# A change to a kernel

A Trainium2 kernel in raw Bass. Each change is traced through the code before it is run; then its result is given, and at the end why.

## The inputs

From the reference program:

~~~python
kernel_name = 'mk_decoder_preln_d2_seqx_r4_3fa9d4'
~~~

The reference program's inputs, by name, type and shape:

~~~text
x: float32 [32, 100, 256]
ctx_512: float32 [32, 361, 128]
L0_attn_Wq: float32 [16, 256, 64]
L0_attn_Wk: float32 [16, 256, 64]
L0_attn_Wv: float32 [16, 256, 64]
L0_attn_Wo: float32 [16, 64, 256]
L0_attn_bq: float32 [16, 64]
L0_attn_bk: float32 [16, 64]
L0_attn_bv: float32 [16, 64]
L0_attn_bo: float32 [256]
L0_xattn_Wq: float32 [256, 256]
L0_xattn_Wkv: float32 [512, 128]
L0_xattn_Wo: float32 [256, 256]
L0_ffn_gate_w: float32 [256, 8]
L0_ffn_Wg: float32 [8, 256, 704]
L0_ffn_Wu: float32 [8, 256, 704]
L0_ffn_Wd: float32 [8, 704, 256]
L0_ffn_Sg: float32 [256, 352]
L0_ffn_Su: float32 [256, 352]
L0_ffn_Sd: float32 [352, 256]
L1_attn_W1: float32 [256, 768]
L1_attn_b1: float32 [768]
L1_attn_W2: float32 [256, 256]
L1_attn_b2: float32 [256]
L1_xattn_Wq: float32 [256, 1024]
L1_xattn_Wk: float32 [128, 1024]
L1_xattn_Wv: float32 [128, 1024]
L1_xattn_Wo: float32 [1024, 256]
L1_xattn_bo: float32 [256]
L1_ffn_gate_weight: float32 [64, 256]
L1_ffn_e_bias: float32 [64]
L1_ffn_w1: float32 [64, 128, 256]
L1_ffn_w2: float32 [64, 256, 128]
L1_ffn_w3: float32 [64, 128, 256]
L1_ffn_shared_gate: float32 [256, 256]
L1_ffn_shared_up: float32 [256, 256]
L1_ffn_shared_down: float32 [256, 256]
~~~

## The kernel

This version passes the check below. Parts that the changes do not touch are left out, as marked.

~~~python
from contextlib import ExitStack
import concourse.bass as bass
from concourse import mybir
F32 = mybir.dt.float32
I32 = mybir.dt.int32
U32 = mybir.dt.uint32
ALU = mybir.AluOpType
ACT = mybir.ActivationFunctionType
AX = mybir.AxisListType
B, S, D = 32, 100, 256
KC = D // 128
H = 16
CTX, CTXD = 361, 128
EPS = 1e-5
MASKED = -100000.0
class Shared:
    def __init__(self, nc, sem):
        self.nc, self.sem = nc, sem
class Banks:
    def __init__(self, k, first, n):
        self.PS, self.first, self.n, self.uses = k.PS, first, n, k.uses
        self.filled, self.moved = k.filled[first:first + n], k.moved[first:first + n]
    def plan(self, names):
        self.bank = {name: n % self.n for n, name in enumerate(names)}
        self.order = {name: n // self.n for n, name in enumerate(names)}
        self.per = [len(range(b, len(names), self.n)) for b in range(self.n)]
        assert len(self.bank) == len(names)
        self.base = self.uses[self.first:self.first + self.n]
        return self
    def done(self, turns):
        for b in range(self.n):
            self.uses[self.first + b] += turns * self.per[b]
    def at(self, name, p, *shape):
        n = 1
        for q in shape:
            n *= q
        flat = self.PS[0:p, self.first + self.bank[name], 0:n]
        if len(shape) == 2:
            return flat.rearrange("p (a b) -> p a b", a=shape[0])
        if len(shape) == 3:
            return flat.rearrange("p (a b c) -> p a b c", a=shape[0], b=shape[1])
        return flat
    def before(self, name, i):
        b = self.bank[name]
        return i * self.per[b] + (self.base[b] + self.order[name])
    def wait_free(self, pe, name, i, *moved):
        last = {self.bank[name]: self.order[name]}
        for m in moved:
            b = self.bank[m]
            last[b] = max(last.get(b, 0), self.order[m] + 1)
        for b, n in last.items():
            pe.wait_ge(self.moved[b], i * self.per[b] + (self.base[b] + n + 1))
    def fill_done(self, ins, name):
        ins.then_inc(self.filled[self.bank[name]], 1)
    def wait_full(self, eng, name, i):
        eng.wait_ge(self.filled[self.bank[name]], self.before(name, i) + 1)
    def move_done(self, ins, name):
        ins.then_inc(self.moved[self.bank[name]], 1)
    def wait_moved(self, eng, i, *names):
        last = {}
        for m in names:
# ... lines 62 to 67 stand in the diff
    step.wait(dve, i)
    dve.sem_inc(ln.passed, 1)
    for u in range(len(xs)):
        step.done(dve.bn_aggr(ln.mv[:, u, :], ln.stats[:, u, :]))
    step.wait(dve, i)
    dve.tensor_scalar(ln.var[:], ln.mv[:, :, 1], EPS, None, ALU.add).then_inc(ln.var_ready, 1)
    dve.wait_ge(ln.rstd_ready, t + 1)
    if stored is not None:
        dve.wait_ge(stored, t * 16)
    for u, x in enumerate(xs):
        dve.tensor_scalar(ln.xn[:, u, :], x, ln.mv[:, u, 0:1], ln.rstd[:, u:u + 1],
                          ALU.subtract, ALU.mult).then_inc(ln.xn_ready, 1)
LN_STEPS = 4
def layer_norm_rstd(pool, ln, t):
    pool.wait_ge(ln.var_ready, t + 1)
    pool.tensor_tensor(ln.rstd[:], ln.var[:], ln.half[:], ALU.pow).then_inc(ln.rstd_ready, 1)
class NormOfAll:
    GROUP = 17
    def __init__(self, k, sb, name):
        self.k, self.turns = k, (B + 2) // self.GROUP
        self.stats, self.mv = sb(name + "_stats", [S, self.GROUP, 6]), sb(name + "_mv", [S, self.GROUP, 2])
        self.mean, self.var = sb(name + "_mean", [S, B + 2]), sb(name + "_var", [S, B + 2])
        self.rstd, self.half = sb(name + "_rstd", [S, B + 2]), sb(name + "_half", [S, B + 2])
        self.xn = sb(name + "_xn", [S, 2, D])
        self.var_ready, self.rstd_ready = k.sem(name + "_var_ready"), k.sem(name + "_rstd_ready")
        self.xn_ready, self.passed = k.sem(name + "_xn_ready"), k.sem(name + "_wait_passed")
        self.step = Chain(k.sem(name + "_step"), 2 * self.GROUP + 2)
    def find(self, dve):
        X, step = self.k.X, self.step
        assert self.turns * self.GROUP == B + 2
        with dve.Fori(0, self.turns) as t:
            for n in range(self.GROUP):
                step.done(dve.bn_stats(self.stats[:, n, :], X[:, self.GROUP * t + n, :]))
            step.wait(dve, t)
            dve.sem_inc(self.passed, 1)
            for n in range(self.GROUP):
                step.done(dve.bn_aggr(self.mv[:, n, :], self.stats[:, n, :]))
            step.wait(dve, t)
            dve.sem_inc(self.passed, 1)
# ... lines 107 to 109 left out
            step.wait(dve, t)
        dve.sem_inc(self.var_ready, 1)
        dve.wait_ge(self.rstd_ready, 2)
    def root(self, pool):
        pool.memset(self.half[:], -0.5).then_inc(self.rstd_ready, 1)
        pool.wait_ge(self.rstd_ready, 1)
        pool.wait_ge(self.var_ready, 1)
        pool.tensor_tensor(self.rstd[:], self.var[:], self.half[:], ALU.pow).then_inc(self.rstd_ready, 1)
    def apply(self, dve, t, stored=None):
        if stored is not None:
            dve.wait_ge(stored, t * 16)
            dve.sem_inc(self.passed, 1)
        for u in range(2):
            at = 2 * t + u
            dve.tensor_scalar(self.xn[:, u, :], self.k.X[:, at, :], self.mean[:, bass.ds(at, 1)],
                              self.rstd[:, bass.ds(at, 1)], ALU.subtract, ALU.mult).then_inc(self.xn_ready, 1)
class Chain:
    def __init__(self, sem, per):
        self.sem, self.per, self.n = sem, per, 0
    def done(self, ins):
        self.n += 1
        ins.then_inc(self.sem, 1)
    def wait(self, eng, i):
        eng.wait_ge(self.sem, i * self.per + self.n)
    def link(self, eng, i, ins):
        self.done(ins)
        self.wait(eng, i)
    def end(self):
        assert self.n == self.per, (self.n, self.per)
class Norm:
    def __init__(self, sb, sem, name, half):
        self.half = half
        self.stats, self.mv = sb(name + "_stats", [S, 2, 6]), sb(name + "_mv", [S, 2, 2])
        self.var, self.rstd = sb(name + "_var", [S, 2]), sb(name + "_rstd", [S, 2])
        self.xn = sb(name + "_xn", [S, 2, D])
        self.var_ready, self.rstd_ready = sem(name + "_var_ready"), sem(name + "_rstd_ready")
        self.xn_ready, self.passed = sem(name + "_xn_ready"), sem(name + "_wait_passed")
def turn_norm(pe, k, ln, xb, t):
    xb.wait_free(pe, "xT", t)
    pe.wait_ge(ln.xn_ready, t * 2 + 2)
# ... lines 150 to 154 left out
def self_attention(k, w):
    nc, X = k.nc, k.X
    A = 64
    T = H * A // 128
    TURNS = B // 2
    GH = 4
    G = H // GH
    with ExitStack() as ctx:
        def sb(name, shape):
            return ctx.enter_context(nc.sbuf_tensor(name, shape, F32))
        sem = k.sem
        wq, wk, wv = (sb(n, [128, KC, H * A]) for n in ("a_wq", "a_wk", "a_wv"))
        wo = sb("a_wo", [128, T, D])
        bq, bk = sb("a_bq", [128, T]), sb("a_bk", [128, T])
        bv, bo = sb("a_bv", [S, H, A]), sb("a_bo", [S, D])
        ln = Norm(sb, sem, "a", k.half)
        xT = sb("a_xT", [128, KC, 2, S])
        qT = sb("a_qT", [128, T, 2 * S])
# ... lines 173 to 176 left out
        pT = sb("a_pT", [S, 2, G, GH, S])
        den = sb("a_den", [S, 2, G, GH])
        o = sb("a_o", [S, 2, H * A])
        oT = sb("a_oT", [128, 2, T, S])
        loaded, prepared = sem("a_loaded"), sem("a_prepared")
        shifted, exped, bq_scaled = sem("a_shifted"), sem("a_exped"), sem("a_bq_scaled")
        chain = Chain(sem("a_dve_step"), LN_STEPS + 2 + 4 * G)
# ... lines 184 to 195 left out
        bank = banks.at
# ... lines 197 to 210 left out
            def _(pool):
                pool.memset(v[:, :, :, A:A + 1], 1.0).then_inc(prepared, 1)
                pool.wait_ge(prepared, 1)
                pool.memset(kT[:], 0.0).then_inc(prepared, 1)
                layer_norm_rstd(pool, ln, 0)
                with pool.Fori(0, TURNS) as i:
                    layer_norm_rstd(pool, ln, i + 1)
# ... lines 218 to 378 left out
def cross_attention(k, w, name, A, scale):
    nc, X = k.nc, k.X
    HT = 128 // A
    T = H // HT
    TURNS = B // 2
    KEYS, CH = 121, 3
    HG = 4 if A == 64 else H
    VB = min(H * A, 512)
    NP, NT = 6, 4
    with ExitStack() as ctx:
        def sb(n, shape):
            return ctx.enter_context(nc.sbuf_tensor(f"{name}_{n}", shape, F32))
        def sem(n):
            return k.sem(f"{name}_{n}")
        FOLD = A == 64
        if FOLD:
            wqT, wkT = sb("wqT", [128, T, D]), sb("wkT", [128, T, 128])
            wqk = sb("wqk", [128, KC, H, 128])
        else:
            wq, wk = sb("wq", [128, KC, T * 128]), sb("wk", [128, T * 128])
        wv, wo = sb("wv", [128, H * A]), sb("wo", [128, T, D])
        bo = sb("bo", [S, D])
        ln = Norm(lambda n, shape: ctx.enter_context(nc.sbuf_tensor(n, shape, F32)), k.sem, name, k.half)
        xT = sb("xT", [128, KC, 2, S])
        cT = sb("cT", [128, 2, KEYS * CH])
        qT = sb("qT", [128, T, HT, 2 * S])
# ... lines 405 to 407 left out
        nmx = sb("nmx", [S, 2, H])
        p = sb("p", [S, NP, KEYS * CH])
        pT = sb("pT", [KEYS, NT, CH, S])
        den = sb("den", [S, 2, H])
        o = sb("o", [S, 2, H, A])
        oT = sb("oT", [128, 2, T, S])
        loaded, prepared, ctx_loaded = sem("loaded"), sem("prepared"), sem("ctx_loaded")
        max_ready = sem("max_ready")
# ... lines 416 to 429 left out
        folds = [(c, g) for c in range(KC) for g in range(H // 4)] if FOLD else []
        folding = Banks(k, 0, 5).plan([f"w{c}{g}" for c, g in folds])
# ... lines 432 to 437 left out
        ob = Banks(k, 5, 2).plan([f"o{u}.{g}" for u in range(2) for g in range(H // HG)])
        xb = Banks(k, 7, 1).plan(["xT"])
        bank = banks.at
        on_act = [n for n in range(2 * H) if n % 2]
        chain = Chain(sem("dve_step"), LN_STEPS + 2 * H // HG + (2 if w["bo"] is not None else 0))
        with nc.Block() as block:
# ... lines 444 to 558 left out
            def _(act):
                def move_norm(t):
                    xb.wait_full(act, "xT", t)
# ... lines 562 to 565 left out
                for c, g in folds:
                    folding.wait_full(act, f"w{c}{g}", 0)
                    to = wqk[:, c].rearrange("p (t r) n -> p t r n", r=HT)[:, g // HT * 4:g // HT * 4 + 4, g % HT, :]
# ... lines 569 to 571 left out
                act.wait_ge(prepared, PREPARED)
                with act.Fori(0, TURNS) as i:
# ... lines 574 to 579 left out
                    for kind, u, h in steps:
                        name, n = f"{kind}{u}.{h}", u * H + h
                        if kind == "s":
                            act.wait_ge(max_ready, i * (2 * H) + (n + 1))
                            banks.move_done(act.activation(p[:, n % NP, 0:CTX], bank(name, S, CTX), ACT.Exp,
                                                           bias=nmx[:, u, h:h + 1]), name)
# ... lines 586 to 592 left out
            def _(dve):
                first = Chain(sem("dve_first"), LN_STEPS)
                layer_norm(dve, ln, first, 0, 0, [X[:, u, :] for u in range(2)])
                if w["bo"] is not None:
                    dve.wait_ge(loaded, LOADED)
                dve.wait_ge(prepared, PREPARED)
                with dve.Fori(0, TURNS) as i:
# ... lines 600 to 613 left out
                    for u in range(2):
                        for c in range(CH):
                            for n in range(H * A // VB):
# ... lines 617 to 619 left out
                                banks.move_done(dve.tensor_copy(v[:, u, c, hs, 0:A],
                                                                bank(name, KEYS, VB // A, A)), name)
                    for kind, u, h in steps:
                        name, n = f"{kind}{u}.{h}", u * H + h
                        if kind == "s":
                            banks.wait_full(dve, name, i)
                            dve.tensor_reduce(nmx[:, u, h:h + 1], bank(name, S, CTX), AX.X, ALU.max,
                                              negate=True).then_inc(max_ready, 1)
                        elif kind == "p" and n not in on_act:
                            banks.wait_full(dve, name, i)
                            banks.move_done(dve.tensor_copy(pT[:, n % NT], bank(name, KEYS, CH, S)), name)
                        elif kind == "o" and h % HG == HG - 1:
                            g = h // HG
                            ob.wait_full(dve, f"o{u}.{g}", i)
                            ps = ob.at(f"o{u}.{g}", S, HG, A + 1)
                            hs = slice(g * HG, (g + 1) * HG)
                            chain.link(dve, i, dve.reciprocal(den[:, u, hs], ps[:, :, A]))
                            ob.move_done(dve.tensor_tensor(
                                o[:, u, hs, :], ps[:, :, 0:A], den[:, u, hs].unsqueeze(2).broadcast_to([S, HG, A]),
                                ALU.mult), f"o{u}.{g}")
                        elif kind == "t" and u == 0 and h == 0:
                            layer_norm(dve, ln, chain, i + 1, i, [X[:, 2 * i + 2 + b, :] for b in range(2)])
                        elif kind == "y":
                            banks.wait_full(dve, name, i)
                            banks.move_done(dve.tensor_tensor(X[:, 2 * i + u, :], X[:, 2 * i + u, :],
                                                              bank(name, S, D), ALU.add), name)
                    chain.end()
# ... lines 647 to 652 stand in the diff
    T = H // HT
    TURNS = B // 2
    with ExitStack() as ctx:
        def sb(n, shape):
            return ctx.enter_context(nc.sbuf_tensor(n, shape, F32))
        sem = k.sem
        wq, wk = sb("d_wq", [128, KC, T * 128]), sb("d_wk", [128, KC, T * 128])
        wv, wo = sb("d_wv", [128, KC, D]), sb("d_wo", [128, KC, D])
        bq, bk = sb("d_bq", [128, T]), sb("d_bk", [128, T])
        bv, bo = sb("d_bv", [S, D]), sb("d_bo", [S, D])
        ln = Norm(sb, sem, "d", k.half)
        xT = sb("d_xT", [128, KC, 2, S])
        qT, kT = sb("d_qT", [128, T, HT, 2 * S]), sb("d_kT", [128, T, 2 * S])
        v = sb("d_v", [S, 2, D])
        sT = sb("d_sT", [S, 2, H, S])
        o = sb("d_o", [S, 2, D])
        oT = sb("d_oT", [128, 2, KC, S])
        loaded = sem("d_loaded")
        chain = Chain(sem("d_dve_step"), LN_STEPS + 2)
        banks, xb = Banks(k, 0, 7), Banks(k, 7, 1).plan(["xT"])
        banks.plan(["q0", "k0", "v0", "v1"] + [f"s{u}{r}" for u in range(2) for r in range(H // GH)]
                   + ["o0", "o1", "t0", "t1", "y0", "y1"])
        bank = banks.at
        with nc.Block() as block:
            @block.sync
            def _(sp):
                for t, src in ((wq, w["Wq"]), (wk, w["Wk"]), (wv, w["Wv"]), (wo, w["Wo"])):
                    sp.dma_start(t[:], src.rearrange("(c p) n -> p c n", p=128)).then_inc(loaded, 16)
                for t, src in ((bq, w["bq"]), (bk, w["bk"])):
                    sp.dma_start(t[:], src).then_inc(loaded, 16)
                for t, src in ((bv, w["bv"]), (bo, w["bo"])):
                    sp.dma_start(t[:], src.partition_broadcast(S)).then_inc(loaded, 16)
            LOADED = 8 * 16
            @block.gpsimd
            def _(pool):
                layer_norm_rstd(pool, ln, 0)
                with pool.Fori(0, TURNS) as i:
                    layer_norm_rstd(pool, ln, i + 1)
            @block.tensor
            def _(pe):
                pe.wait_ge(loaded, LOADED)
                turn_norm(pe, k, ln, xb, 0)
                with pe.Fori(0, TURNS) as i:
                    xb.wait_moved(pe, i, "xT")
# ... lines 697 to 793 left out
    def __init__(self, sb):
        self.above, self.equal = sb("above", [S, 2, 8, 8]), sb("equal", [S, 2, 8, 8])
        self.rank, self.sel = sb("rank", [S, 2, 8]), sb("sel", [S, 2, 8])
# ... lines 797 to 808 left out
    def __init__(self, k, name, places, x_rows):
        self.places, self.x_rows = places, x_rows
        self.xn = k.nc.dram_tensor(name + "_xn_rows", (B * S, D), F32).ap()
        self.table = k.nc.dram_tensor(name + "_table", (places, 2), I32).ap()
TILES = 2 * B * S // 128 + 7
SLOTS = TILES + 3
NO_TOKEN = 1 << 20
DROPPED = 32768.0
def route(k, w, name, E, xall, dispatch, shared=None):
    nc, X = k.nc, k.X
    TURNS = B // 2
    GROUPS, TOP, CAP, FACTOR = 8, 8, 256, 2.5
    with ExitStack() as ctx:
        def sb(n, shape):
            return ctx.enter_context(nc.sbuf_tensor(f"{name}_{n}", shape, F32))
        def sem(n):
            return k.sem(f"{name}_{n}")
        gate = sb("gate", [128, KC, E])
        ln = NormOfAll(k, lambda n, shape: ctx.enter_context(nc.sbuf_tensor(n, shape, F32)), name)
        xT = sb("xT", [128, KC, 2, S])
# ... lines 829 to 832 left out
        loaded, act_asked, act_done = sem("loaded"), sem("act_asked"), sem("act_done")
        before = sb("before", [S, 2, E])
# ... lines 835 to 859 left out
            passed, started = sem("passed"), sem("started")
# ... lines 861 to 876 left out
        chain = Chain(sem("dve_step"), steps)
# ... lines 878 to 991 left out
                first = Chain(sem("dve_first"), 1)
# ... lines 993 to 999 left out
                    def link(ins):
                        chain.link(dve, i, ins)
# ... lines 1002 to 1133 left out
def shared_expert(k, w, name, width, xall, beside=None):
    nc, X = k.nc, k.X
    IT = -(-width // 128)
    I = IT * 128
    NB = 4
    TURNS = B // NB
    with ExitStack() as ctx:
        def sb(n, shape):
            return ctx.enter_context(nc.sbuf_tensor(f"{name}_{n}", shape, F32))
        wg, wu, wd = sb("wg", [128, KC, I]), sb("wu", [128, KC, I]), sb("wd", [128, IT, D])
        gated, h = sb("gated", [128, IT, NB * S]), sb("h", [128, IT, NB * S])
        loaded = k.sem(f"{name}_loaded")
# ... lines 1146 to 1149 left out
            def _(sp):
                sp.dma_start(wg[:], w["G"].rearrange("(c p) n -> p c n", p=128)).then_inc(loaded, 16)
                sp.dma_start(wu[:], w["U"].rearrange("(c p) n -> p c n", p=128)).then_inc(loaded, 16)
                sp.dma_start(wd[:], w["D"].rearrange("(t p) n -> p t n", p=128)).then_inc(loaded, 16)
                if beside is not None:
                    beside.sync(sp)
            @block.gpsimd
            def _(pool):
                if beside is not None:
                    beside.gpsimd(pool)
# ... lines 1160 to 1180 left out
            def _(act):
                with act.Fori(0, TURNS) as j:
                    for t in range(IT):
                        banks.wait_full(act, f"g{t}", j)
                        banks.move_done(act.activation(gated[:, t, :], banks.at(f"g{t}", 128, NB * S), ACT.Silu),
                                        f"g{t}")
# ... lines 1187 to 1200 left out
class Sending:
    NB = 4
    def __init__(self, k, sb, name, dispatch, wgu, w, gu_loaded):
        self.dispatch, self.wgu, self.w, self.gu_loaded = dispatch, wgu, w, gu_loaded
        self.rows_now = sb(name + "_rows_now", [S, self.NB, 2], I32)
        self.entries_now = sb(name + "_entries_now", [S, self.NB, 2, 2], F32)
        self.ready, self.sent, self.started = (k.sem(f"{name}_{n}") for n in ("ready", "sent", "started"))
# ... lines 1208 to 1213 left out
    def gpsimd(self, pool):
        NB = self.NB
# ... lines 1216 to 1235 left out
    nc, X = k.nc, k.X
    TURNS = TILES + 1
# ... lines 1238 to 1242 left out
        def sb(n, shape, dt=F32):
            return ctx.enter_context(nc.sbuf_tensor(f"{name}_{n}", shape, dt))
        def sem(n):
            return k.sem(f"{name}_{n}")
# ... lines 1247 to 1251 left out
        xg, xT = sb("xg", [128, 2, D]), sb("xT", [128, KC, 128])
# ... lines 1253 to 1321 left out
                def turn_x(t, v, gathers):
                    xb.wait_free(pe, "x", t)
                    pe.wait_ge(gathered[v], gathers * 16)
                    for c in range(KC):
                        last = pe.transpose(xb.at("x", 128, KC, 128)[:, c, :], xg[:, v, c * 128:(c + 1) * 128],
                                            k.ident[:])
                    xb.fill_done(last, "x")
# ... lines 1329 to 1368 left out
                def move_x(t):
                    xb.wait_full(act, "x", t)
                    xb.move_done(act.activation(xT[:], xb.at("x", 128, KC, 128), ACT.Copy), "x")
# ... lines 1372 to 1411 left out
def gathered_experts(k, w, name, dispatch):
    nc, X = k.nc, k.X
    Q = 4
    E = 64
    TURNS = E // Q
    NW = 2 * KC * 128 + D
    with ExitStack() as ctx:
        def sb(n, shape, dt=F32):
            return ctx.enter_context(nc.sbuf_tensor(f"{name}_{n}", shape, dt))
        def sem(n):
            return k.sem(f"{name}_{n}")
# ... lines 1423 to 1426 left out
        xT = sb("xT", [128, Q, KC, 256])
# ... lines 1428 to 1437 left out
        ident = k.ident
# ... lines 1439 to 1467 left out
                def add(i, q):
                    banks.wait_moved(pool, i, f"y{q}")
                    pool.sem_inc(started, 1)
                    for half in range(2):
                        pool.indirect_dma_start(
                            out=dispatch.x_rows, in_=y[:, q, half, :], in_offset=None,
                            out_offset=bass.IndirectOffsetOnAxis(ap=y_token_now[:, q, half:half + 1].bitcast(U32), axis=0),
                            bounds_check=B * S - 1, oob_is_err=False, compute_op=ALU.add).then_inc(added[q], 16)
# ... lines 1476 to 1530 left out
            def _(act):
                with act.Fori(0, TURNS) as i:
                    for q in range(Q):
                        banks.wait_full(act, f"x{q}", i)
                        banks.move_done(act.activation(xT[:, q], banks.at(f"x{q}", 128, KC, 256), ACT.Copy), f"x{q}")
                    for q in range(Q):
                        banks.wait_full(act, f"g{q}", i)
                        act.activation(gated[:, q, :], banks.at(f"g{q}", 128, 2, 256)[:, 0, :], ACT.Silu)\
                           .then_inc(silu_done, 1)
# ... lines 1540 to 1556 left out
def layer0_mixture(k, gate, shared, routed):
    nc = k.nc
    with ExitStack() as stage:
        def sb(n, shape, dt=F32):
            return stage.enter_context(nc.sbuf_tensor(n, shape, dt))
# ... lines 1562 to 1566 left out
        with ExitStack() as with_x:
            wgu = with_x.enter_context(nc.sbuf_tensor("c_wgu", [128, 8, 2, KC, 704], F32))
            with nc.sbuf_tensor("c_xall", [128, KC, B + 2, S], F32) as xall:
                route(k, gate, "c_gate", 8, xall, d)
                with ExitStack() as small:
                    def sb2(n, shape, dt=F32):
                        return small.enter_context(nc.sbuf_tensor(n, shape, dt))
# ... lines 1574 to 1580 left out
def decoder(nc, w, x, ctx_T, out):
    with ExitStack() as ctx:
        def sem(name):
            return ctx.enter_context(nc.semaphore(name))
        k = Shared(nc, sem)
        k.X = ctx.enter_context(nc.sbuf_tensor("X", [S, B + 2, D], F32))
        k.ident = ctx.enter_context(nc.sbuf_tensor("ident", [128, 128], F32))
        k.causal = ctx.enter_context(nc.sbuf_tensor("causal", [S, S], F32))
        k.PS = ctx.enter_context(nc.psum_tensor("PS", [128, 8, 512], F32))
        k.filled, k.moved = [sem(f"bank{b}_filled") for b in range(8)], [sem(f"bank{b}_moved") for b in range(8)]
        k.uses = [0] * 8
# ... lines 1592 to 1597 left out
        k.half = ctx.enter_context(nc.sbuf_tensor("minus_half", [S, 2], F32))
        x_loaded, made = sem("x_loaded"), sem("constants_made")
        k.x, k.x_rest_loaded = x, sem("x_rest_loaded")
        with nc.Block() as block:
            @block.sync
            def _(sp):
                sp.dma_start(k.X[:, 0:2], k.x[0:2].rearrange("b s d -> s b d")).then_inc(x_loaded, 16)
                sp.wait_ge(x_loaded, 16)
            @block.gpsimd
            def _(pool):
                for moved in k.moved:
                    pool.sem_inc(moved, 1)
                pool.memset(k.X[:, B:B + 2], 0.0).then_inc(made, 1)
                pool.memset(k.half[:], -0.5).then_inc(made, 1)
                pool.memset(k.ident[:], 0.0).then_inc(made, 1)
                pool.memset(k.causal[:], 3.0e38).then_inc(made, 1)
                for t in (k.keep, k.earlier, k.ones, k.ahead):
                    pool.memset(t[:], 1.0).then_inc(made, 1)
                pool.wait_ge(made, 8)
                pool.memset(k.one_rows[:], 1.0).then_inc(made, 1)
                pool.memset(k.quarter_rows[:], 16 ** -0.5).then_inc(made, 1)
                pool.wait_ge(made, 10)
                for n, t in enumerate((k.one_rows, k.quarter_rows)):
                    pool.affine_select(out=t[:], in_=t[:], compare_op=ALU.is_ge, fill=0.0,
                                       base=0, pattern=[[-16, 8]], channel_multiplier=1).then_inc(made, 1)
                    pool.wait_ge(made, 11 + 2 * n)
                    pool.affine_select(out=t[:], in_=t[:], compare_op=ALU.is_ge, fill=0.0,
                                       base=15, pattern=[[16, 8]], channel_multiplier=-1).then_inc(made, 1)
                pool.affine_select(out=k.keep[:], in_=k.keep[:], compare_op=ALU.is_ge, fill=0.0,
                                   base=0, pattern=[[1, S]], channel_multiplier=-1).then_inc(made, 1)
                pool.affine_select(out=k.earlier[:], in_=k.earlier[:], compare_op=ALU.is_gt, fill=0.0,
                                   base=0, pattern=[[1, S]], channel_multiplier=-1).then_inc(made, 1)
                pool.affine_select(out=k.ahead[:], in_=k.ahead[:], compare_op=ALU.is_gt, fill=0.0,
                                   base=0, pattern=[[1, 8], [-1, 8]], channel_multiplier=0).then_inc(made, 1)
                pool.affine_select(out=k.ident[:], in_=k.ident[:], compare_op=ALU.not_equal, fill=1.0,
                                   base=0, pattern=[[-1, 128]], channel_multiplier=1).then_inc(made, 1)
                pool.affine_select(out=k.causal[:], in_=k.causal[:], compare_op=ALU.is_ge, fill=MASKED,
                                   base=0, pattern=[[-1, S]], channel_multiplier=1).then_inc(made, 1)
                pool.wait_ge(made, 19)
        k.ctx_T = ctx_T
        self_attention(k, w["L0_attn"])
# ... lines 1639 to 1645 stand in the diff
    import concourse.bacc as bacc
    from concourse.bass_utils import run_bass_kernel_spmd
    nc = bacc.Bacc("TRN2", target_bir_lowering=False, num_devices=1)
    arrays, w = {}, {}
    def give(name, a):
        a = np.ascontiguousarray(a)
        arrays["in_" + name] = a
        return nc.dram_tensor("in_" + name, a.shape, mybir.dt.from_np(a.dtype), kind="ExternalInput").ap()
    def heads_last(a):
        return np.transpose(a, (1, 0, 2)).reshape(a.shape[1], -1)
    def rows(a):
        return a.reshape(-1, 128).T
    I = {n: np.asarray(a) for n, a in inputs.items()}
    x = give("x", I["x"])
    ctx_T = give("ctx_T", np.pad(np.transpose(I["ctx_512"], (0, 2, 1)), ((0, 0), (0, 0), (0, 2))))
    w["L0_attn"] = dict(
        Wq=give("a_Wq", heads_last(I["L0_attn_Wq"])), Wk=give("a_Wk", heads_last(I["L0_attn_Wk"])),
        Wv=give("a_Wv", heads_last(I["L0_attn_Wv"])), Wo=give("a_Wo", I["L0_attn_Wo"].reshape(H * 64, D)),
        bq=give("a_bq", rows(I["L0_attn_bq"])), bk=give("a_bk", rows(I["L0_attn_bk"])),
        bv=give("a_bv", I["L0_attn_bv"].reshape(-1)), bo=give("a_bo", I["L0_attn_bo"]))
    w["L0_xattn"] = dict(
        Wq=give("b_Wq", I["L0_xattn_Wq"].T), Wk=give("b_Wk", I["L0_xattn_Wkv"][0:D].T),
        Wv=give("b_Wv", I["L0_xattn_Wkv"][D:2 * D].T), Wo=give("b_Wo", I["L0_xattn_Wo"].T), bo=None)
    w["L1_xattn"] = dict(
        bo=give("e_bo", I["L1_xattn_bo"]),
        WqT=give("e_WqT", I["L1_xattn_Wq"].T), WkT=give("e_WkT", I["L1_xattn_Wk"].T),
        Wv=give("e_Wv", I["L1_xattn_Wv"]), Wo=give("e_Wo", I["L1_xattn_Wo"]))
    def columns(a, n):
        return np.pad(a, [(0, 0)] * (a.ndim - 1) + [(0, n - a.shape[-1])])
# ... lines 1675 to 1677 left out
    w["L1_attn"] = dict(
        Wk=give("d_Wk", W1[:, 0:D]), Wq=give("d_Wq", W1[:, D:2 * D]),
        Wv=give("d_Wv", W1[:, 2 * D:]), Wo=give("d_Wo", I["L1_attn_W2"]),
# ... lines 1681 to 1683 left out
    w["L0_experts"] = dict(
        G=give("c_G", I["L0_ffn_Wg"]), U=give("c_U", I["L0_ffn_Wu"]),
        D=give("c_D", turned(columns(turned(I["L0_ffn_Wd"]), 768))))
    w["L0_shared"] = dict(
        G=give("c_SG", columns(I["L0_ffn_Sg"], 384)), U=give("c_SU", columns(I["L0_ffn_Su"], 384)),
        D=give("c_SD", turned(columns(turned(I["L0_ffn_Sd"]), 384))))
# ... lines 1690 to 1694 left out
    w["L1_shared"] = dict(
        G=give("f_SG", I["L1_ffn_shared_gate"].T), U=give("f_SU", I["L1_ffn_shared_up"].T),
        D=give("f_SD", I["L1_ffn_shared_down"].T))
# ... lines 1698 to 1701 left out
~~~

## The check

Each version is built for the chip and then run in the instruction-level simulator with its race detector on. The run must end, and the outputs must be finite and agree with the reference within bounds. A version can fail by a data race, a semaphore race, a deadlock, NaN or inf, wrong values, a read of memory that it has not written, or a refusal by the build. The simulator fills memory that was never written with NaN and refuses most reads of bytes that still belong to an earlier tile.

## Change 1, to the kernel above

~~~diff
--- before.py
+++ after.py
@@ -62,6 +62,60 @@
             last[self.bank[m]] = max(last.get(self.bank[m], 0), self.order[m])
         for b, n in last.items():
             eng.wait_ge(self.moved[b], i * self.per[b] + (self.base[b] + n + 2))
+class Ring:
+    def __init__(self, k, first, n):
+        self.PS, self.first, self.n, self.uses = k.PS, first, n, k.uses
+        self.filled, self.moved = k.filled[first:first + n], k.moved[first:first + n]
+    def plan(self, names):
+        self.bank = {name: n % self.n for n, name in enumerate(names)}
+        self.order = {name: n // self.n for n, name in enumerate(names)}
+        self.per = [len(range(b, len(names), self.n)) for b in range(self.n)]
+        assert len(self.bank) == len(names)
+        self.base = self.uses[self.first:self.first + self.n]
+        return self
+    def done(self, turns):
+        for b in range(self.n):
+            self.uses[self.first + b] += (turns + 1) * self.per[b]
+    def at(self, name, p, *shape):
+        n = 1
+        for q in shape:
+            n *= q
+        flat = self.PS[0:p, self.first + self.bank[name], 0:n]
+        if len(shape) == 2:
+            return flat.rearrange("p (a b) -> p a b", a=shape[0])
+        if len(shape) == 3:
+            return flat.rearrange("p (a b c) -> p a b c", a=shape[0], b=shape[1])
+        return flat
+    def before(self, name, i):
+        b = self.bank[name]
+        return i * self.per[b] + (self.base[b] + self.per[b] + self.order[name])
+    def wait_free(self, pe, name, i):
+        pe.wait_ge(self.moved[self.bank[name]], self.before(name, i) + 1)
+    def fill_done(self, ins, name):
+        ins.then_inc(self.filled[self.bank[name]], 1)
+    def wait_full(self, eng, name, i):
+        eng.wait_ge(self.filled[self.bank[name]], self.before(name, i) + 1)
+    def move_done(self, ins, name):
+        ins.then_inc(self.moved[self.bank[name]], 1)
+    def wait_moved(self, eng, i, *names):
+        last = {}
+        for m in names:
+            if self.bank[m] not in last or self.order[m] > self.order[last[self.bank[m]]]:
+                last[self.bank[m]] = m
+        for m in last.values():
+            eng.wait_ge(self.moved[self.bank[m]], self.before(m, i) + 2)
+    def wait_moved_last_turn(self, eng, i, *names):
+        last = {}
+        for m in names:
+            if self.bank[m] not in last or self.order[m] > self.order[last[self.bank[m]]]:
+                last[self.bank[m]] = m
+        for b, m in last.items():
+            eng.wait_ge(self.moved[b], i * self.per[b] + (self.base[b] + self.order[m] + 2))
+    def pass_over(self, pe, *names):
+        for m in names:
+            self.wait_free(pe, m, -1)
+            pe.sem_inc(self.filled[self.bank[m]], 1)
+            pe.sem_inc(self.moved[self.bank[m]], 1)
 def layer_norm(dve, ln, step, t, i, xs, stored=None):
     for u, x in enumerate(xs):
         step.done(dve.bn_stats(ln.stats[:, u, :], x))
@@ -647,6 +701,283 @@
         banks.done(TURNS)
         ob.done(TURNS)
         xb.done(TURNS + 1)
+def norm_statistics(dve, ln, step, i, xs):
+    for u, x in enumerate(xs):
+        step.done(dve.bn_stats(ln.stats[:, u, :], x))
+    step.wait(dve, i)
+    dve.sem_inc(ln.passed, 1)
+    for u in range(len(xs)):
+        step.done(dve.bn_aggr(ln.mv[:, u, :], ln.stats[:, u, :]))
+    step.wait(dve, i)
+    dve.tensor_scalar(ln.var[:], ln.mv[:, :, 1], EPS, None, ALU.add).then_inc(ln.var_ready, 1)
+def norm_apply(dve, ln, t, xs):
+    dve.wait_ge(ln.rstd_ready, t + 1)
+    for u, x in enumerate(xs):
+        dve.tensor_scalar(ln.xn[:, u, :], x, ln.mv[:, u, 0:1], ln.rstd[:, u:u + 1],
+                          ALU.subtract, ALU.mult).then_inc(ln.xn_ready, 1)
+def packed_cross_attention(k, w, name, scale):
+    nc, X = k.nc, k.X
+    A, HT, T = 64, 2, 8
+    TURNS = B // 2
+    KEYS, CH = 121, 3
+    ROWS, GROUPS = 128, 13
+    SLOTS, LAG, NP = 2 * GROUPS, 3, 6
+    PAIRS = H // 2
+    pair_ready = [(2 * S * j + 2 * S - 1) // ROWS for j in range(PAIRS)]
+    weighed = {(u, j): u * GROUPS + pair_ready[j] + LAG + 1 for u in range(2) for j in range(PAIRS)}
+    with ExitStack() as ctx:
+        def sb(n, shape):
+            return ctx.enter_context(nc.sbuf_tensor(f"{name}_{n}", shape, F32))
+        def sem(n):
+            return k.sem(f"{name}_{n}")
+        wqT, wkT = sb("wqT", [128, T, D]), sb("wkT", [128, T, 128])
+        wqk = sb("wqk", [128, KC, H, 128])
+        wv, wo, bo = sb("wv", [128, H * A]), sb("wo", [128, T, D]), sb("bo", [S, D])
+        ln = Norm(lambda n, shape: ctx.enter_context(nc.sbuf_tensor(n, shape, F32)), k.sem, name, k.half)
+        xT = sb("xT", [128, KC, 2, S])
+        cT = sb("cT", [128, 2, KEYS * CH])
+        qT = sb("qT", [128, 2 * H * S + ROWS - H * S % ROWS])
+        qT_heads = qT[:, 0:2 * H * S].rearrange("p (u h s) -> p h u s", u=2, h=H)
+        v = sb("v", [KEYS, 2, CH, H, A])
+        nmx, den, rden = sb("nmx", [ROWS, SLOTS]), sb("den", [ROWS, SLOTS]), sb("rden", [ROWS, SLOTS])
+        p = sb("p", [ROWS, NP, KEYS * CH])
+        pT = sb("pT", [KEYS, CH, H * S])
+        oT = sb("oT", [128, 2, T, S])
+        loaded, prepared = sem("loaded"), sem("prepared")
+        ctx_loaded = [sem(f"ctx_loaded{u}") for u in range(2)]
+        max_ready, scaled = sem("max_ready"), sem("scaled")
+        folds = [(c, g) for c in range(KC) for g in range(H // 4)]
+        folding = Banks(k, 0, 5).plan([f"w{c}{g}" for c, g in folds])
+        folding.done(1)
+        sr = Banks(k, 0, 2).plan([f"s{n}" for n in range(SLOTS)])
+        tr = Banks(k, 2, 2).plan([f"p{n}" for n in range(SLOTS)])
+        ob = Banks(k, 4, 2).plan([f"o{u}{g}" for u in range(2) for g in range(2)])
+        vs = [[f"v{u}{c}{n}" for c in range(CH) for n in range(2)] for u in range(2)]
+        qs = [f"q{j}" for j in range(H // 2)]
+        mr = Ring(k, 6, 2).plan(vs[1] + ["xT", "y0"] + vs[0] + qs + ["y1"])
+        chain = Chain(sem("dve_step"), LN_STEPS + SLOTS + 2)
+        with nc.Block() as block:
+            @block.sync
+            def _(sp):
+                sp.dma_start(wqT[:], w["WqT"].rearrange("(t p) n -> p t n", p=128)).then_inc(loaded, 16)
+                sp.dma_start(wkT[:], w["WkT"].rearrange("(t p) n -> p t n", p=128)).then_inc(loaded, 16)
+                sp.dma_start(wv[:], w["Wv"]).then_inc(loaded, 16)
+                sp.dma_start(wo[:], w["Wo"].rearrange("(t p) n -> p t n", p=128)).then_inc(loaded, 16)
+                sp.dma_start(bo[:], w["bo"].partition_broadcast(S)).then_inc(loaded, 16)
+                for u in range(2):
+                    sp.dma_start(cT[:, u], k.ctx_T[u]).then_inc(ctx_loaded[u], 16)
+                with sp.Fori(0, TURNS - 1) as i:
+                    for u in range(2):
+                        sr.wait_full(sp, f"s{u * GROUPS + GROUPS - 1}", i)
+                        sp.dma_start(cT[:, u], k.ctx_T[bass.ds(2 * i + (2 + u), 1)].rearrange("o p n -> p (o n)"))\
+                          .then_inc(ctx_loaded[u], 16)
+                sr.wait_full(sp, f"s{GROUPS - 1}", TURNS - 1)
+                sp.dma_start(cT[:, 0], k.ctx_T[0]).then_inc(ctx_loaded[0], 16)
+                sp.wait_ge(ctx_loaded[0], (TURNS + 1) * 16)
+            LOADED = 80
+            PREPARED = 2
+            @block.gpsimd
+            def _(pool):
+                pool.memset(p[:, :, CTX:KEYS * CH], 0.0).then_inc(prepared, 1)
+                pool.memset(qT[:, 2 * H * S:], 0.0).then_inc(prepared, 1)
+                layer_norm_rstd(pool, ln, 0)
+                with pool.Fori(0, TURNS) as i:
+                    layer_norm_rstd(pool, ln, i + 1)
+            @block.tensor
+            def _(pe):
+                def turn_x(i):
+                    mr.wait_free(pe, "xT", i)
+                    pe.wait_ge(ln.xn_ready, (i + 1) * 2 + 2)
+                    for c in range(KC):
+                        for u in range(2):
+                            last = pe.transpose(mr.at("xT", 128, KC, 2, S)[:, c, u, :],
+                                                ln.xn[:, u, c * 128:(c + 1) * 128], k.ident[0:S, 0:S])
+                    mr.fill_done(last, "xT")
+                def queries(j, i):
+                    mr.wait_free(pe, f"q{j}", i)
+                    for t in range(2):
+                        for c in range(KC):
+                            last = pe.matmul(mr.at(f"q{j}", 128, 2, 2 * S)[:, t, :], wqk[:, c, 2 * j + t, :],
+                                             xT[:, c].rearrange("p u s -> p (u s)"),
+                                             start=(c == 0), stop=(c == KC - 1))
+                    mr.fill_done(last, f"q{j}")
+                def values(u, m, i):
+                    c, n = divmod(m, 2)
+                    mr.wait_free(pe, f"v{u}{c}{n}", i)
+                    mr.fill_done(pe.matmul(mr.at(f"v{u}{c}{n}", KEYS, 512), cT[:, u, c * KEYS:(c + 1) * KEYS],
+                                           wv[:, n * 512:(n + 1) * 512], start=True, stop=True), f"v{u}{c}{n}")
+                pe.wait_ge(loaded, LOADED)
+                for c, g in folds:
+                    folding.wait_free(pe, f"w{c}{g}", 0)
+                    for n in range(4):
+                        t, row = g // HT * 4 + n, g % HT * A
+                        last = pe.matmul(folding.at(f"w{c}{g}", 128, 4, 128)[:, n, :],
+                                         wqT[row:row + A, t, c * 128:(c + 1) * 128], wkT[row:row + A, t, :],
+                                         start=True, stop=True)
+                    folding.fill_done(last, f"w{c}{g}")
+                mr.pass_over(pe, *vs[1])
+                turn_x(-1)
+                mr.pass_over(pe, "y0")
+                pe.wait_ge(ctx_loaded[0], 16)
+                for m in range(2 * CH):
+                    values(0, m, -1)
+                folding.wait_moved(pe, 0, *[f"w{c}{g}" for c, g in folds])
+                mr.wait_moved(pe, -1, "xT")
+                for j in range(H // 2):
+                    queries(j, -1)
+                mr.pass_over(pe, "y1")
+                pe.wait_ge(prepared, PREPARED)
+                with pe.Fori(0, TURNS) as i:
+                    mr.wait_moved_last_turn(pe, i, *qs)
+                    for n in range(SLOTS + LAG + 1):
+                        if n < SLOTS:
+                            u, at = n // GROUPS, n // GROUPS * H * S + n % GROUPS * ROWS
+                            sr.wait_free(pe, f"s{n}", i)
+                            sr.fill_done(pe.matmul(sr.at(f"s{n}", ROWS, CTX), qT[:, at:at + ROWS],
+                                                   cT[:, u, 0:CTX], start=True, stop=True), f"s{n}")
+                        if n < 3:
+                            if n == 0:
+                                pe.wait_ge(ctx_loaded[1], i * 16 + 16)
+                            values(1, 2 * n, i)
+                            values(1, 2 * n + 1, i)
+                        if n == 6:
+                            turn_x(i)
+                        if LAG <= n < SLOTS + LAG:
+                            m = n - LAG
+                            tr.wait_free(pe, f"p{m}", i)
+                            pe.wait_ge(scaled, i * SLOTS + (m + 1))
+                            for c in range(CH):
+                                last = pe.transpose(tr.at(f"p{m}", KEYS, CH, ROWS)[:, c, :],
+                                                    p[:, m % NP, c * KEYS:(c + 1) * KEYS], k.ident[:])
+                            tr.fill_done(last, f"p{m}")
+                        if 19 <= n < 19 + 2 * CH:
+                            if n == 19:
+                                pe.wait_ge(ctx_loaded[0], i * 16 + 32)
+                            values(0, n - 19, i)
+                        if n >= SLOTS:
+                            if n == SLOTS:
+                                mr.wait_moved(pe, i, "xT")
+                            for j in (2 * (n - SLOTS), 2 * (n - SLOTS) + 1):
+                                queries(j, i)
+                        for u in range(2):
+                            for j in range(PAIRS):
+                                if weighed[u, j] != n:
+                                    continue
+                                o = f"o{u}{j // 4}"
+                                tr.wait_moved(pe, i, f"p{u * GROUPS + pair_ready[j]}")
+                                if j == 0 and u == 0:
+                                    mr.wait_moved_last_turn(pe, i, *vs[0])
+                                if j == 0 and u == 1:
+                                    mr.wait_moved(pe, i, *vs[1])
+                                if j % 4 == 0:
+                                    ob.wait_free(pe, o, i)
+                                for c in range(CH):
+                                    for r in range(2):
+                                        h = 2 * j + r
+                                        last = pe.matmul(ob.at(o, 128, 4, S)[r * A:(r + 1) * A, j % 4, :],
+                                                         v[:, u, c, h, :], pT[:, c, h * S:(h + 1) * S],
+                                                         start=(c == 0), stop=(c == CH - 1))
+                                if j % 4 == 3:
+                                    ob.fill_done(last, o)
+                        for u in range(2):
+                            if n == (18, SLOTS + LAG)[u]:
+                                ob.wait_moved(pe, i, f"o{u}0", f"o{u}1")
+                                mr.wait_free(pe, f"y{u}", i)
+                                for t in range(T):
+                                    last = pe.matmul(mr.at(f"y{u}", S, D), oT[:, u, t, :], wo[:, t, :],
+                                                     start=(t == 0), stop=(t == T - 1))
+                                mr.fill_done(last, f"y{u}")
+            @block.scalar
+            def _(act):
+                def move_x(i):
+                    mr.wait_full(act, "xT", i)
+                    mr.move_done(act.activation(xT[:], mr.at("xT", 128, KC, 2, S), ACT.Copy), "xT")
+                def move_queries(j, i):
+                    mr.wait_full(act, f"q{j}", i)
+                    mr.move_done(act.activation(qT_heads[:, 2 * j:2 * j + 2], mr.at(f"q{j}", 128, 2, 2, S), ACT.Copy),
+                                 f"q{j}")
+                for c, g in folds:
+                    folding.wait_full(act, f"w{c}{g}", 0)
+                    to = wqk[:, c].rearrange("p (t r) n -> p t r n", r=HT)[:, g // HT * 4:g // HT * 4 + 4, g % HT, :]
+                    folding.move_done(act.activation(to, folding.at(f"w{c}{g}", 128, 4, 128), ACT.Copy, scale=scale),
+                                      f"w{c}{g}")
+                move_x(-1)
+                for j in range(H // 2):
+                    move_queries(j, -1)
+                act.wait_ge(prepared, PREPARED)
+                with act.Fori(0, TURNS) as i:
+                    for n in range(SLOTS + LAG + 1):
+                        if n < SLOTS:
+                            act.wait_ge(max_ready, i * SLOTS + (n + 1))
+                            sr.move_done(act.activation(p[:, n % NP, 0:CTX], sr.at(f"s{n}", ROWS, CTX), ACT.Exp,
+                                                        bias=nmx[:, n:n + 1], accum_out=den[:, n:n + 1]), f"s{n}")
+                        if n == 6:
+                            move_x(i)
+                        if LAG <= n < SLOTS + LAG:
+                            m = n - LAG
+                            at, rows = m % GROUPS * ROWS, min(ROWS, H * S - m % GROUPS * ROWS)
+                            tr.wait_full(act, f"p{m}", i)
+                            tr.move_done(act.activation(pT[:, :, at:at + rows],
+                                                        tr.at(f"p{m}", KEYS, CH, ROWS)[:, :, 0:rows], ACT.Copy), f"p{m}")
+                        if n >= SLOTS:
+                            for j in (2 * (n - SLOTS), 2 * (n - SLOTS) + 1):
+                                move_queries(j, i)
+                        for u in range(2):
+                            for g in range(2):
+                                if weighed[u, 4 * g + 3] == n:
+                                    ob.wait_full(act, f"o{u}{g}", i)
+                                    ob.move_done(act.activation(oT[:, u, 4 * g:4 * g + 4, :],
+                                                                ob.at(f"o{u}{g}", 128, 4, S), ACT.Copy), f"o{u}{g}")
+            @block.vector
+            def _(dve):
+                def move_values(u, m, i):
+                    c, n = divmod(m, 2)
+                    mr.wait_full(dve, f"v{u}{c}{n}", i)
+                    mr.move_done(dve.tensor_copy(v[:, u, c, n * 8:(n + 1) * 8, :],
+                                                 mr.at(f"v{u}{c}{n}", KEYS, 8, A)), f"v{u}{c}{n}")
+                def add(u, i):
+                    mr.wait_full(dve, f"y{u}", i)
+                    mr.move_done(dve.tensor_tensor(X[:, 2 * i + u, :], X[:, 2 * i + u, :], mr.at(f"y{u}", S, D),
+                                                   ALU.add), f"y{u}")
+                first = Chain(sem("dve_first"), LN_STEPS)
+                layer_norm(dve, ln, first, 0, 0, [X[:, u, :] for u in range(2)])
+                dve.wait_ge(loaded, LOADED)
+                dve.wait_ge(prepared, PREPARED)
+                for m in range(2 * CH):
+                    move_values(0, m, -1)
+                with dve.Fori(0, TURNS) as i:
+                    for n in range(SLOTS + 1):
+                        if n < SLOTS:
+                            sr.wait_full(dve, f"s{n}", i)
+                            dve.tensor_reduce(nmx[:, n:n + 1], sr.at(f"s{n}", ROWS, CTX), AX.X, ALU.max,
+                                              negate=True).then_inc(max_ready, 1)
+                        if n:
+                            m = n - 1
+                            sr.wait_moved(dve, i, f"s{m}")
+                            chain.link(dve, i, dve.reciprocal(rden[:, m:m + 1], den[:, m:m + 1]))
+                            dve.tensor_scalar(p[:, m % NP, 0:CTX], p[:, m % NP, 0:CTX], rden[:, m:m + 1], None,
+                                              ALU.mult).then_inc(scaled, 1)
+                        if n < 3:
+                            move_values(1, 2 * n, i)
+                            move_values(1, 2 * n + 1, i)
+                        if n == 4:
+                            norm_statistics(dve, ln, chain, i, [X[:, 2 * i + 2 + b, :] for b in range(2)])
+                        if n == 5:
+                            norm_apply(dve, ln, i + 1, [X[:, 2 * i + 2 + b, :] for b in range(2)])
+                        if n == 9:
+                            for u in range(2):
+                                chain.done(dve.tensor_tensor(X[:, 2 * i + u, :], X[:, 2 * i + u, :], bo[:], ALU.add))
+                        if n == 18:
+                            chain.wait(dve, i)
+                            add(0, i)
+                        if 19 <= n < 19 + 2 * CH:
+                            move_values(0, n - 19, i)
+                    add(1, i)
+                    chain.end()
+        sr.done(TURNS)
+        tr.done(TURNS)
+        ob.done(TURNS)
+        mr.done(TURNS)
 def linear_attention(k, w):
     nc, X = k.nc, k.X
     A, HT, GH = 16, 8, 4
@@ -1639,7 +1970,7 @@
         cross_attention(k, w["L0_xattn"], "b", 16, 16 ** -0.5)
         layer0_mixture(k, w["L0_gate"], w["L0_shared"], w["L0_experts"])
         linear_attention(k, w["L1_attn"])
-        cross_attention(k, w["L1_xattn"], "e", 64, 64 ** -0.5)
+        packed_cross_attention(k, w["L1_xattn"], "e", 64 ** -0.5)
         layer1_mixture(k, w["L1_gate"], w["L1_shared"], w["L1_experts"], out)
 def kernel(**inputs):
     import numpy as np
~~~

### Trace

1. The diff, hunk by hunk.
- `Ring`: like `Banks`, but with one extra turn numbered -1, plus `pass_over` and `wait_moved_last_turn`.
- `norm_statistics` / `norm_apply`: `layer_norm` cut in two.
- `packed_cross_attention`: new. Banks 0-1 `sr`, 2-3 `tr`, 4-5 `ob`, 6-7 `mr`; folding on 0-4 first. New buffers `qT` (3264 columns), `p` (6 slots), `pT` (1600 columns), `den`, `rden`, `oT`; semaphores `ctx_loaded0/1`, `scaled`.
- `decoder`: the "e" call uses the new function.

2. Space. Per partition: weights 41984 B, xT 1600, cT 2904, qT 13056, v 24576, p 8712, pT 19200, oT 6400, small and norm about 2500, in all about 121 KB. X adds 34816 B. This is far below 208 KiB. Bank contents: 361, 384, 400, 400, 512 and 256 fp32 columns, all at most 512.

3. Bank counts. `folding.done(1)` runs before its use; does that spoil folding's own base? `self.base` is a slice copy taken in `plan`, so it does not. Folding has per = [2,2,2,1,1], and `sr`, `tr` and `ob` start from those. `moved` starts one ahead through `pool.sem_inc(moved, 1)`, matching the "+1" and "+2" thresholds.

4. The ring. Names: v1 0-5, xT 6, y0 7, v0 8-13, q 14-21, y1 22. That is 23 names, so bank 6 has 12 and bank 7 has 11. Issue order on PE: v1 at n=0-2, xT at 6, y0 at 18, v0 at 19-24, q at 26-29, y1 at the end of 29. This is the planned order. Turn -1: v1 passed, xT, y0 passed, v0, q, y1 passed. Turn 0's v1 item 0 waits `moved[6]` >= base+13, which is 12 moves and the initial one. `mr.done(16)` adds 17 turns, as executed.

5. Can `pass_over`'s sequencer increments meet another wait? For y0 on bank 7, only the three passed v1 names came before, so no engine fill is pending. For y1 on bank 6, `wait_free` needs q6 moved, so its fill has landed. PE passes a name only after its `wait_free`, hence the increments and waits stay ordered.

6. Context loads. SP overwrites `cT[:, 0]` after s12 is filled; values(0) of that batch ran in the previous turn, and MATMULs complete in program order (Trainium skill, TensorE page). PE at n=19 waits i*16+32: 32 for i=0, 272 for i=15. SP gives 1+15+1 loads = 272. For `cT[:, 1]`, PE at turn 15 waits 256 = 1+15 loads. Successive DMAs on either semaphore are separated by PE's wait, which precedes the s12 or s25 that SP waits for.

7. Packed rows. 1600 = 12*128+64. Slot 12 reads columns 1536-1663, where the last 64 are the other batch's queries, written; slot 25 reads 3136-3263, where the tail is zeroed by `pool.memset(qT[:, 2 * H * S:], 0.0)` and PE waits `prepared`. ACT copies only `rows` = 64 for these slots. `p` columns 361-362 are zeroed and never rewritten.

8. Score pipeline, three engines. PE score n waits exp n-2; DVE reduces n, then scales n-1 after exp n-1; PE transposes n-3 after `scaled` n-2. For n=0, 1, 2 nothing is transposed. No cycle: DVE's step n needs only score n and exp n-1. Slot reuse: exp n overwrites the slot of n-6; its score was issued after transpose n-4, so that read is finished. At the turn boundary, slot 0 was last used by m=24, transposed before the next s0.

9. Norm and chain. Steps: 26 links, 4 norm, 2 bias adds = 32 = `LN_STEPS + SLOTS + 2`. `norm_statistics` at n=4 and `norm_apply` at 5; PE's `turn_x` at 6 waits (i+1)*2+2. `xn` is overwritten only after the turn's scores, which follow the previous `turn_x`. The last turn reads X[32:34], zeroed in the prologue. The bias add at n=9 is waited on at 18 before `add(0, i)`.

10. Values. v0 is rewritten at DVE n=19-24; u=0's weighted sums end at 16, and the v0 fill comes after them on PE. v1 is rewritten after its fill in the next turn, past weighed(1,7) at n=29. PE waits `mr.wait_moved(pe, i, *vs[1])` and the last-turn form for vs[0]; both name the last item of each bank.

11. `pT` has one copy for both batches. `pair_ready` = 1,3,4,6,7,9,10,12; u=0 weighing runs at 5,7,8,10,11,13,14,16. Group 0 of u=1 is transposed at 16 and overwrites columns 0-127, read last at n=5. Every other group is later still than its reader. In the next turn p0 is transposed at n=3, after n=29. Overwrites are safe.

12. Are all the groups of a pair moved before they are read? `tr.wait_moved` names only the last group. Pair 0 needs p0 too: p2's transpose at n=5 waited for p0. In general the transpose of pair_ready+1 covers pair_ready-1, and earlier groups of that parity. The exception is pair 7 of u=1 at n=29: groups 23, 24, 25, and no transpose at 29. p23 and p25 share bank 3, so the count covers both; p24 is in bank 2 and has no direct wait.

13. Does that leave p24 open? Its copy and p25's copy are both ACTIVATEs on the one scalar queue, p24 first. The Trainium skill's PSUM and TensorE pages call ScalarE strict FIFO, and the increment sits on the engine instruction, firing on completion. p25's completion therefore stands for p24's. This is the thinnest ordering in the change.

14. Weighted sums. Output rows 0-63 and 64-127 lie in different quadrants, so the two interleaved accumulations with `start=(c == 0)` do not clear each other (PSUM page: zero regions are per bank and quadrant). Successive j groups are finished before the next start. ACT moves `oT` at 10, 16, 23, 29; PE's y0 at 18 and y1 at 29 wait both. oT's row r*64+a matches `wo`'s "(t p)".

15. End of turn. PE at 29: q6, q7, weighed, o11, then y1 waiting q6 moved; ACT moves q6, q7, then o11; DVE waits in `add(1, i)`. No cycle. qT overwrites follow s25 on PE.

16. Softmax numbers. `accum_out` sums the exps over the free axis; `rden` is linked before the scale, and the two values are `[128,1]` operands. ACT and DVE read an `sr` bank in turn through `max_ready`, and PE refills after the move, so no bank is shared at once.

17. Weighing. No read of unwritten bytes, cycle, wrong index or miscounted semaphore turns up. The riskiest new access is weighed(1,7)'s read of p24's columns, closed by `tr.wait_moved(pe, i, f"p{u * GROUPS + pair_ready[j]}")` together with ScalarE's order. The forecast is a pass.

Verdict before the run: it passes the check (chance of passing: 77 in 100).

### Result

The version passed the check. It also gave the right result on a Trainium2 chip.

## Why change 1 passed

A near version deadlocked:

~~~text
DeadlockException: Deadlock detected!
simulate(): machine quiescent with 11 timeline(s) still parked — deadlock:
  The program has branches, so an instruction said to be still to come may never run.
  Core 0: PE is stuck at I-4190 (RegisterAlu, just before kernel.py:804): e_ctx_loaded0 (Sem185) is 256 and must be >= 272. Everything found on this core that adds to it has run; SP I-3665 (DMACopy, kernel.py:772) is the last in program order.
[cut]
~~~

From that version to this one:

~~~diff
--- before.py
+++ after.py
@@ -772,4 +772,7 @@
                         sp.dma_start(cT[:, u], k.ctx_T[bass.ds(2 * i + (2 + u), 1)].rearrange("o p n -> p (o n)"))\
                           .then_inc(ctx_loaded[u], 16)
+                sr.wait_full(sp, f"s{GROUPS - 1}", TURNS - 1)
+                sp.dma_start(cT[:, 0], k.ctx_T[0]).then_inc(ctx_loaded[0], 16)
+                sp.wait_ge(ctx_loaded[0], (TURNS + 1) * 16)
             LOADED = 80
             PREPARED = 2
~~~

The place where the near version broke is the last turn's wait for a context load. PE at n == 19 runs `pe.wait_ge(ctx_loaded[0], i * 16 + 32)` on every turn, because `values(0, n - 19, i)` prepares the next turn's batch even when no turn follows. At i = 15 it asks for 272.

SP's prologue load gives 16, and `sp.Fori(0, TURNS - 1)` gives 15 * 16 = 240, together 256. The added `sp.dma_start(cT[:, 0], k.ctx_T[0]).then_inc(ctx_loaded[0], 16)` supplies the last 16. It first waits for s12 of turn 15, so the turn's u = 0 scores have read `cT[:, 0]` before it is overwritten.

The near version lacks those three lines. Its message says `e_ctx_loaded0` "is 256 and must be >= 272" and that everything found that adds to it has run. That is this shortfall, and the other parked timelines most likely follow from PE.

`ctx_loaded[1]` needs no extra load: its turn-15 wait is 15 * 16 + 16 = 256, which one prologue load and 15 loop loads meet. The rule comes from the code's counts and the message: each wait must be reachable by the increments issued. The values computed in that extra step are not used, so only the count matters.

The trace in hindsight. Step 6 decided it: 1+15+1 loads make 272, exactly the threshold that the near version missed at 256.

Step 8 is false where it says "DVE's step n needs only score n and exp n-1". Steps 0 to 2 also wait for v1 fills, step 5 for `rstd_ready`, step 18 for y0, steps 19 to 24 for v0, and step 26 has no score. PE issues those fills, and Pool raises `rstd_ready`, without needing a later DVE step, so the absence of a cycle still holds.

Step 9 says too much where it has `xn` overwritten "only after the turn's scores": `norm_apply` runs at DVE's n = 5, when only s0 to s5 of the turn are known to be filled. Those already follow the previous `turn_x` on PE, so its conclusion stands.

The doubt of steps 12 and 13, p24 without a direct wait, raised no race in the simulator. The chip's right result fits ScalarE's strict FIFO but does not prove that order.

To carry over. When a software-pipelined loop prepares the next batch on every turn, add up the producer's prologue, loop and tail increments and compare the sum with the consumer's threshold on the last turn. Do it for each semaphore separately, since here one buffer needed a load after the loop and the other did not.
